# A change to a kernel

A Trainium2 kernel in Tile for eight cores. Each change is traced through the code before it is run; then its result is given, and at the end why.

## The inputs

From the reference program:

~~~python
kernel_name = 'mk_prb_d1_jaxref_r4_2d4126'
~~~

The reference program's inputs, by name, type and shape, before any split over the cores:

~~~text
L0_attn_x: bfloat16 [8, 512, 256]
L0_attn_W_q: bfloat16 [256, 256]
L0_attn_b_q: bfloat16 [256]
L0_attn_W_k: bfloat16 [256, 256]
L0_attn_b_k: bfloat16 [256]
L0_attn_W_v: bfloat16 [256, 256]
L0_attn_b_v: bfloat16 [256]
L0_attn_W_o: bfloat16 [256, 256]
L0_attn_b_o: bfloat16 [256]
L0_attn_rel_k_table: bfloat16 [5, 16]
L0_attn_rel_v_table: bfloat16 [5, 16]
L0_ffn_W_r: bfloat16 [256, 256]
L0_ffn_W_k: bfloat16 [256, 256]
L0_ffn_W_v: bfloat16 [256, 256]
L0_ffn_mu_r: bfloat16 [256]
L0_ffn_mu_k: bfloat16 [256]
~~~

## The kernel

This version passes the check below.

~~~python
import math
import ml_dtypes
import numpy as np
import concourse.replica_groups as rg
from concourse import bass, mybir
from concourse.libnrt import PhysicalAddress
ET = mybir.EngineType
AF = mybir.ActivationFunctionType
ALU = mybir.AluOpType
BF = mybir.dt.bfloat16
F32 = mybir.dt.float32
NCORES = 8
NJ = 4
LIMIT = 41472.0
ORDER = """
warm bn0 mab ag0 sq0 bn1 rc0 ag1 xn0 sq1 tbl tr0 rc1 xn1 eT0 tr1 bn2 mask KB1 bn3 K0 xb0 eT1 Q0 ag3 ag2 eK0 K1
rs2 qA0 QB1 Q1 eK1 qB0 D0 eQ1 D1 SC0 vb qA1 V0 xn3 E0 qB1 xb1 SC1 xn2 misc eV0 tr2 qf0 E1 SC2 emisc eT2 R QB2
pdA1 KB2 M0 E2 Q2 gR pdA0 SC3 eQ2 wtr M1 E3 SC4 abr0 K2 sQ1 dgA abr1 E4 rvd xb2 eK2 SC5 AV0 M3 abrs AV1 E5 wtk
pdB1 rr00 qA2 rr01 sk1 peA abk0 qB2 rr10 abk1 th0 rr11 pdB0 M5 abks pem SC6 sk0 th1 sQ0 SC7 ma0 E6 kk00 ma1
xb3 kk01 E7 dgB mm1 ek0 SC8 V2 peB E8 M7 SC9 eV2 gmm E9 SC10 M4 gr1 M8 kk10 mm0 E10 kk11 SC11 ek1 M9 wtv M6
E11 md0 ewv SC12 nr0 gtr kv1 nm0 E12 M2 ma2 SC13 eF1 AV4 AV3 E13 mm2 SC14 ma3 ot0 gr2 AV5 AV2 E14 md1 mm3 ifV
kv0 nr1 SC15 eO0 pz0 M12 SC16 nm1 E15 eF0 pj0 AV8 AV11 E16 AV7 M13 yo0 AV6 SC17 X0 ot1 AV9 E17 M16 AV10 eO1
md2 SC18 nr2 pz1 pj1 nm2 M17 E18 SC19 yo1 ot2 pz2 AV13 X1 eO2 E19 AV12 AV18 pj2 AV14 AV15 yo2 md30 AV17 X2
md31 nr30 AV19 nm30 AV16 nr31 nm31 ot30 pz3 eO30 ot31 eO31 pj30 pj31 yo3 X3
"""
NC_ = 128 + 8 + 2 + 2
def input_shard_spec():
    return {"L0_attn_x": (("core_a", "core_b", "hbm"), None, None)}
def _consts():
    c = np.zeros((128, NC_), np.float32)
    p = np.arange(128)
    c[p, p] = 1.0
    c[p, 128 + p // 16] = 1.0
    c[:, 136] = (p // 16) % 2 == 0
    c[:, 137] = (p // 16) % 2 == 1
    c[0, 138:140] = -1.0
    c[1, 138] = 1.0
    c[2, 139] = 1.0
    return c.astype(ml_dtypes.bfloat16)
def _addr(arm, rank):
    base = arm.logical - arm.logical % NCORES
    return PhysicalAddress.from_phys(rg.logical_to_physical_core_id(base + rank, trn_type="TRN2"))
def kernel(tc, ins, outs):
    nc = tc.nc
    x, out = ins["L0_attn_x"], outs[0]
    W = {k: ins["L0_attn_W_" + k] for k in "qkvo"}
    B = {k: ins["L0_attn_b_" + k] for k in "qkvo"}
    FW = {k: ins["L0_ffn_W_" + k] for k in "rkv"}
    mu = {k: ins["L0_ffn_mu_" + k] for k in "rk"}
    rk, rv = ins["L0_attn_rel_k_table"], ins["L0_attn_rel_v_table"]
    cdram = nc.inline_tensor(_consts(), name="kconsts")
    V, S, G, T = nc.vector, nc.scalar, nc.gpsimd, nc.tensor
    with (
        tc.sbuf_pool(name="sb", bufs=1) as sb,
        tc.psum_pool(name="pss", bufs=2) as pss,
        tc.psum_pool(name="pso", bufs=1) as pso,
        tc.psum_pool(name="psm", bufs=3) as psm,
        tc.manual_schedule(),
    ):
        def tl(shape, name, dt=BF):
            return sb.tile(shape, dt, name=name)
        def pm(shape, name, dt=F32):
            return psm.tile(shape, dt, name=name, tag="m")
        every = [tl([128, NCORES, 256], f"every{j}") for j in range(NJ)]
        Y = [tl([128, 256], f"y{j}") for j in range(NJ)]
        X = tl([128, 4, 256], "X")
        cst = tl([128, NC_], "cst")
        rows = tl([1, 2, 256], "rows")
        bvb, bob, rvb = tl([128, 256], "bvb"), tl([128, 256], "bob"), tl([128, 48], "rvb")
        rkrep = tl([5, 8, 16], "rkrep")
        w = {k: tl([128, 2, 256], "w" + k) for k in "qkvo"}
        fw = {k: tl([128, 2, 256], "fw" + k) for k in "rkv"}
        ident, b8, D = cst[:, 0:128], cst[:, 128:136], cst[0:5, 138:140]
        xv = x[0].rearrange("(j p) c -> p j c", p=128)
        def ld(e, t, src):
            e.dma_start(out=t, in_=src)
        def wsrc(a):
            return a[:, :].rearrange("(a p) d -> p a d", p=128)
        def row(e, i, src):
            ld(e, rows[:, i], src[:].unsqueeze(0))
        ones = tl([128, 512], "ones")
        bqk = tl([128, 2, 2, 128], "bqk")
        V.memset(bqk[:], 0.0)
        S.preload_act_table_set("sqrt_and_others")
        ld(nc.sync, X[:, 0], xv[:, 0])
        ld(nc.scalar, cst[:], cdram[:, :])
        ld(nc.sync, X[:, 1], xv[:, 1])
        ld(nc.sync, w["k"][:], wsrc(W["k"]))
        ld(nc.sync, w["q"][:], wsrc(W["q"]))
        ld(nc.sync, X[:, 2:4], xv[:, 2:4])
        ld(G, bqk[0:1, 1].rearrange("p a b -> p (a b)"), B["k"][:].unsqueeze(0))
        ld(G, bqk[0:1, 0].rearrange("p a b -> p (a b)"), B["q"][:].unsqueeze(0))
        ld(G, bqk[1:2, 1].rearrange("p a (h d) -> p (a h) d", d=16), rk[0:1, :].unsqueeze(1).to_broadcast([1, 16, 16]))
        ld(nc.sync, w["v"][:], wsrc(W["v"]))
        ld(nc.sync, bvb[:], B["v"][:].unsqueeze(0).to_broadcast([128, 256]))
        ld(nc.sync, rvb[:], rv[0:3, :].rearrange("r d -> (r d)").unsqueeze(0).to_broadcast([128, 48]))
        ld(nc.sync, bob[:], B["o"][:].unsqueeze(0).to_broadcast([128, 256]))
        ld(nc.sync, fw["r"][:], wsrc(FW["r"]))
        ld(nc.sync, fw["k"][:], wsrc(FW["k"]))
        row(nc.sync, 0, mu["r"])
        row(nc.sync, 1, mu["k"])
        ld(nc.sync, rkrep[:], rk[:, :].unsqueeze(1).to_broadcast([5, 8, 16]))
        ld(nc.sync, fw["v"][:], wsrc(FW["v"]))
        wov = W["o"][:, :].rearrange("(t g r) d -> t r g d", t=2, g=2)
        for t in range(2):
            ld(nc.sync, w["o"][64 * t : 64 * t + 64], wov[t])
        with tc.collective(
            replica_groups=[list(range(NCORES))], shared_outs=[e[:] for e in every], sems=NJ
        ) as cc:
            xnT = tl([128, 2, 514], "xnT")
            KT = tl([128, 2, 514], "KT")
            QAB = tl([128, 2, 2, 512], "QAB")
            VV = tl([128, 4, 2, 16, 17], "VV")
            maskA = tl([128, 2, 256], "maskA")
            eps = tl([128, 1], "eps", F32)
            vb = tl([128, 16, 16], "vb")
            nhalf = tl([128, 2], "nhalf", F32)
            okm = tl([128, 2, 128], "okm", mybir.dt.uint16)
            rvd = tl([128, 2, 17], "rvd")
            OT = tl([128, 4, 2, 128], "OT")
            warm = tl([128, 512], "warm")
            V.memset(warm[:], 0.0)
            V.memset(ones[:], 1.0)
            V.memset(eps[:], 1e-5)
            G.memset(nhalf[:], -0.5)
            G.memset(xnT[:, :, 0:2], 0.0)
            G.memset(KT[:, :, 0:2], 0.0)
            G.memset(VV[:, :, 1, :, 16:17], 1.0)
            G.memset(VV[0:1, 0, 0], 0.0)
            G.memset(rvd[:, :, 16:17], 0.0)
            G.memset(okm[:], 1)
            G.memset(OT[:], 0.0)
            def warmup(n):
                ps = pss.tile([128, 2, 512], F32, name="pswarm", tag="s")
                for i in range(n):
                    T.matmul(ps[:, i % 2], lhsT=warm[:, 0:128], rhs=warm[:], start=True, stop=True, skip_group_check=True)
            st = tl([128, 4, 6], "st", F32)
            mv = tl([128, 4, 2], "mv", F32)
            ve = tl([128, 4], "ve", F32)
            rstd = tl([128, 4], "rstd", F32)
            nmr = tl([128, 4], "nmr", F32)
            xn = tl([128, 4, 256], "xn")
            def stats(j):
                V.bn_stats(st[:, j], X[:, j])
                V.bn_aggr(mv[:, j], st[:, j])
            def rs(j0, n):
                s = slice(j0, j0 + n)
                G.tensor_scalar(ve[:, s], mv[:, s, 1], 1e-5, None, ALU.add)
                G.tensor_tensor(rstd[:, s], ve[:, s], nhalf[:, 0:n], ALU.pow)
            def rs_act(j):
                S.activation(ve[:, j : j + 1], mv[:, j, 1:2], AF.Sqrt, bias=eps[:])
            def xnorm(j):
                V.tensor_scalar(xn[:, j], X[:, j], mv[:, j, 0:1], rstd[:, j : j + 1], ALU.subtract, ALU.mult)
            def xnorm_act(j):
                G.tensor_scalar(nmr[:, j : j + 1], mv[:, j, 0:1], rstd[:, j : j + 1], -1.0, ALU.mult, ALU.mult)
                S.activation(xn[:, j], X[:, j], AF.Identity, bias=nmr[:, j : j + 1], scale=rstd[:, j : j + 1])
            psT_ = {}
            def tr(j0, n):
                ps = psT_[j0] = pm([128, 2, n * 128], "psT", BF)
                for j in range(j0, j0 + n):
                    for c in range(2):
                        T.transpose(
                            ps[:, c, 128 * (j - j0) : 128 * (j - j0) + 128], xn[:, j, 128 * c : 128 * c + 128], ident
                        )
            def eT(j0, n):
                V.tensor_copy(xnT[:, :, 2 + 128 * j0 : 2 + 128 * (j0 + n)], psT_[j0][:])
            mAB = tl([128, 2], "mAB", F32)
            def qk_bias(nm, j0, n):
                qk_tile(nm, j0, n)
                for t in range(2):
                    T.matmul(
                        ps_[nm, j0][:, t], lhsT=bqk[:, "qk".index(nm), t], rhs=ones[:, 0 : 128 * n],
                        start=(t == 0), stop=False, skip_group_check=True,
                    )
            def qk_mm(nm, j0, n):
                ps = ps_[nm, j0]
                for t in range(2):
                    for c in range(2):
                        T.matmul(
                            ps[:, t], lhsT=w[nm][:, c, 128 * t : 128 * t + 128],
                            rhs=xnT[:, c, 2 + 128 * j0 : 2 + 128 * (j0 + n)],
                            start=False, stop=(c == 1), skip_group_check=True,
                        )
            Qf = tl([128, 2, 512], "Qf")
            ps_ = {}
            def qk_tile(nm, j0, n):
                if j0 == 0:
                    if "qk0" not in ps_:
                        ps_["qk0"] = pss.tile([128, 2, 512], F32, name="psqk0", tag="s")
                    ps_[nm, j0] = ps_["qk0"][:, "kq".index(nm), 0:256].rearrange("p (a b) -> p a b", a=2)
                else:
                    ps_[nm, j0] = pm([128, 2, 128 * n], "ps" + nm)[:]
            def qk_pe(nm, j0, n):
                if j0 == 0:
                    qk_bias(nm, j0, n)
                qk_mm(nm, j0, n)
            def ev_k(j0, n):
                s = slice(2 + 128 * j0, 2 + 128 * (j0 + n))
                V.tensor_copy(KT[:, :, s], ps_["k", j0])
            def ev_q(j0, n):
                s = slice(128 * j0, 128 * (j0 + n))
                V.tensor_copy(Qf[:, :, s], ps_["q", j0])
            def q_a(j0, n):
                s = slice(128 * j0, 128 * (j0 + n))
                V.tensor_tensor(QAB[:, 0, :, s], Qf[:, :, s], maskA[:, :, 0 : 128 * n], ALU.mult)
            def q_b(j0, n):
                s = slice(128 * j0, 128 * (j0 + n))
                V.tensor_tensor(QAB[:, 1, :, s], Qf[:, :, s], QAB[:, 0, :, s], ALU.subtract)
            U = [(0, 0, 0), (0, 0, 1)]
            U += [(1, 1, 0), (1, 1, 1), (0, 1, 0), (0, 1, 1)]
            U += [(k, 2, t) for k in (2, 1, 0) for t in range(2)]
            U += [(k, 3, t) for t in range(2) for k in (3, 2, 0, 1)]
            PT = {u: tl([128, 8, 128], f"PT{u[0]}{u[1]}{u[2]}") for u in U}
            pst_ = {}
            def score(u):
                k, j, gp = u
                ps = pss.tile([128, 2, 2, 256], F32, name="pssc", tag="s")
                for t in range(2):
                    for b in range(2):
                        r = 64 * gp + 32 * b
                        T.matmul(
                            ps[:, b, t],
                            lhsT=KT[r : r + 32, t, 2 + 128 * k : 130 + 128 * k],
                            rhs=QAB[r : r + 32, :, t, 128 * j : 128 * j + 128],
                            start=True, stop=True, skip_group_check=True,
                        )
                pst_[u] = ps
            def expu(u):
                k, j, gp = u
                S.activation(
                    PT[u][:].rearrange("p h q -> p (h q)"), pst_[u][:].rearrange("p b t x -> p (b t x)"), AF.Exp, scale=0.25
                )
            def maskp(u):
                k, j, gp = u
                if k == j:
                    G.affine_select(
                        PT[u][:], PT[u][:], [[0, 8], [1, 128]], ALU.is_ge, 0.0, base=-2, channel_multiplier=-1
                    )
                elif k == j - 1:
                    a = PT[u][96:128, :, 0:1]
                    G.affine_select(a, a, [[0, 8], [0, 1]], ALU.is_ge, 0.0, base=30, channel_multiplier=-1)
            po = {}
            def av(u):
                k, j, gp = u
                first = j not in po
                if first:
                    po[j] = pso.tile([128, 272], F32, name="po", tag="o")
                for t in range(2):
                    for b in range(2):
                        for e in range(2):
                            h = 8 * gp + 4 * t + 2 * b + e
                            T.matmul(
                                po[j][:, 17 * h : 17 * h + 17], lhsT=PT[u][:, 4 * b + 2 * t + e],
                                rhs=VV[:, k, 1, h], start=(first and t + b + e == 0), stop=False,
                                skip_group_check=True,
                            )
            def av_md(j, gp=None):
                hs = slice(0, 16) if gp is None else slice(8 * gp, 8 * gp + 8)
                for m in range(2):
                    T.matmul(
                        po[j][:, 17 * hs.start : 17 * hs.stop], lhsT=ident,
                        rhs=md[:, j, m, hs].rearrange("p h d -> p (h d)"),
                        start=False, stop=(m == 1), skip_group_check=True,
                    )
            def hperm(a):
                return a.rearrange("p (t g r) -> p g t r", t=2, g=2)
            def vproj(jp):
                ps = ps_["v", jp] = pm([128, 2, 256], "psv")
                for jj in range(2):
                    j = 2 * jp + jj
                    for c in range(2):
                        T.matmul(
                            ps[:, jj], lhsT=xnT[:, c, 2 + 128 * j : 130 + 128 * j], rhs=hperm(w["v"][:, c]),
                            start=(c == 0), stop=(c == 1),
                        )
            def eV(jp):
                ps = ps_["v", jp]
                V.tensor_tensor(
                    VV[:, 2 * jp : 2 * jp + 2, 1, :, 0:16], ps[:].rearrange("p j (h d) -> p j h d", d=16),
                    vb[:].unsqueeze(1).to_broadcast([128, 2, 16, 16]), ALU.add,
                )
                j0 = 2 * jp
                nc.sync.dma_start(out=VV[1:128, j0 : j0 + 2, 0], in_=VV[0:127, j0 : j0 + 2, 1])
                lo = max(j0, 1)
                nc.sync.dma_start(out=VV[0:1, lo : j0 + 2, 0], in_=VV[127:128, lo - 1 : j0 + 1, 1])
            rd = tl([128, 6], "rd", F32)
            R = tl([128, 2, 8], "R")
            def misc_b():
                ps = ps_["misc"] = pm([128, 8], "psmisc")
                T.matmul(ps[:, 0:2], lhsT=rkrep[:].rearrange("r h d -> r (h d)"), rhs=D, start=True, stop=True)
                for wi in range(2):
                    for c in range(2):
                        T.matmul(
                            ps[:, 2 + 2 * wi + c : 3 + 2 * wi + c], lhsT=rows[:, wi, 128 * c : 128 * c + 128],
                            rhs=ones[0:1, 0:1], start=True, stop=True,
                        )
            def e_misc():
                V.tensor_copy(rd[:], ps_["misc"][:, 0:6])
            def mk_R():
                for m in range(2):
                    G.tensor_scalar(R[:, m], b8, rd[:, m : m + 1], None, ALU.mult)
            pd = tl([128, 2, 2, 512], "pd")
            pe = tl([128, 4, 2, 16], "pe")
            md = tl([128, 4, 2, 16, 17], "md")
            def pdm(hf, m):
                s = slice(256 * hf, 256 * hf + 256)
                V.tensor_tensor(
                    pd[:, m, :, s], Qf[:, :, s], KT[:, :, 1 + m + 256 * hf : 257 + m + 256 * hf], ALU.mult
                )
            def diag_j(ps, s, first=True):
                for t in range(2):
                    o = ps.rearrange("p m (g t r) -> p t m g r", g=2, t=2)[:, t]
                    T.matmul(
                        o, lhsT=Qf[:, t, s], rhs=R[:].rearrange("p m (g r) -> p m g r", g=2), start=(first and t == 0), stop=False,
                        skip_group_check=True,
                    )
                    for m in range(2):
                        T.matmul(o[:, m], lhsT=pd[:, m, t, s], rhs=b8, start=False, stop=True, skip_group_check=True)
            def diag_pe(hf):
                ps = ps_["pst", hf] = pm([128, 2, 2, 16], "pst")
                for jj in range(2):
                    j = 2 * hf + jj
                    diag_j(ps[:, jj], slice(128 * j, 128 * j + 128), jj == 0)
            def pexp(hf):
                S.activation(pe[:, 2 * hf : 2 * hf + 2], ps_["pst", hf][:], AF.Exp, scale=0.25)
            def md_add(j):
                V.tensor_tensor(md[:, j], VV[:, j], rvd[:].unsqueeze(2).to_broadcast([128, 2, 16, 17]), ALU.add)
            def md_mul(j):
                G.tensor_tensor(md[:, j], md[:, j], pe[:, j].unsqueeze(3).to_broadcast([128, 2, 16, 17]), ALU.mult)
            rl = tl([128, 4, 16], "rl", F32)
            On = tl([128, 4, 16, 16], "On")
            def pov(j):
                return po[j][:].rearrange("p (h d) -> p h d", d=17)
            def nrec(j, hs):
                V.reciprocal(rl[:, j, hs], pov(j)[:, hs, 16])
            def nmul(j, hs):
                V.tensor_tensor(
                    On[:, j, hs], pov(j)[:, hs, 0:16],
                    rl[:, j, hs].unsqueeze(2).to_broadcast([128, hs.stop - hs.start, 16]), ALU.mult,
                )
            def ot(j, cs):
                ps = ps_["ot", j, cs[0]] = pm([128, len(cs), 128], "pot", BF)
                for i, c in enumerate(cs):
                    T.transpose(ps[:, i], On[:, j, 8 * c : 8 * c + 8, :].rearrange("p h d -> p (h d)"), ident)
            def eO(j, cs):
                n = len(cs)
                V.copy_predicated(OT[:, j, cs[0] : cs[0] + n], okm[:, 0:n], ps_["ot", j, cs[0]][:])
            py = {}
            xb = tl([128, 4, 256], "xb")
            def xbias(j):
                G.tensor_tensor(xb[:, j], X[:, j], bob[:], ALU.add)
            def proj0(j):
                py[j] = pm([128, 256], "py")
                T.matmul(py[j][:], lhsT=ident, rhs=xb[:, j], start=True, stop=False)
            def proj(j, cs):
                for c in cs:
                    T.matmul(py[j][:], lhsT=OT[:, j, c], rhs=w["o"][:, c], start=False, stop=(c == 1))
            def yout(j):
                V.tensor_tensor(Y[j][:], py[j][:], F[:, j], ALU.add)
            ov = out[:, :, :].rearrange("b (j p) c -> j p b c", p=128)
            def exchange(j):
                for arm in tc.SwitchCoreId(engines=[ET.Pool, ET.SP], n=128):
                    rank = arm.logical % NCORES
                    root = _addr(arm, 0)
                    if rank != 0:
                        mask = rg.get_dma_mask_from_physical(arm.pa.phys, root.phys)
                        cc.remote_dma(
                            every[j][:, rank, :], Y[j][:], remote_sem=cc.sems[j],
                            pid=root.pnc, routing_id=root.rid, dma_engine_mask=mask,
                        )
                    else:
                        if j == 0:
                            cc.wait_entry_barrier(synchronizes=[])
                        n = 0
                        for r in range(1, NCORES):
                            src = _addr(arm, r)
                            n += bin(rg.get_dma_mask_from_physical(src.phys, arm.pa.phys)).count("1")
                        nc.sync.dma_start(out=ov[j][:, 0], in_=Y[j][:])
                        cc.wait_inc(cc.sems[j], n, acquire=[every[j][:]])
                        nc.sync.dma_start(out=ov[j][:, 1:8], in_=every[j][:, 1:8])
            AB = tl([128, 2, 2, 2, 256], "AB")
            wvT = tl([128, 2, 256], "wvT")
            th = tl([128, 4, 256], "th")
            ka = tl([128, 2, 512], "ka")
            kr = tl([128, 2, 512], "kr")
            F = tl([128, 4, 256], "F")
            def wtr(nm):
                ps = ps_["w", nm] = pm([128, 2, 256], "pswt", BF)
                for a in range(2):
                    for c in range(2):
                        T.transpose(ps[:, c, 128 * a : 128 * a + 128], fw[nm][:, a, 128 * c : 128 * c + 128], ident)
            def e_wv():
                V.tensor_scalar(wvT[:], ps_["w", "v"][:], 0.5, None, ALU.mult)
            def abm(nm, c):
                wi = "rk".index(nm)
                V.tensor_scalar(
                    AB[:, wi, 0, c], ps_["w", nm][:, c], rd[:, 2 + 2 * wi + c : 3 + 2 * wi + c], None, ALU.mult
                )
            def abs_(nm):
                wi = "rk".index(nm)
                V.tensor_tensor(AB[:, wi, 1], ps_["w", nm][:], AB[:, wi, 0], ALU.subtract)
            CP = [(0, 0), (1, 0), (0, 1), (1, 1)]
            def ffn_r(jp, jj):
                if jj == 0:
                    ps_["r", jp] = pm([128, 2, 256], "psr")
                ps = ps_["r", jp]
                if True:
                    j = 2 * jp + jj
                    for i, (c, pv) in enumerate(CP):
                        T.matmul(
                            ps[:, jj], lhsT=xnT[:, c, 2 - pv + 128 * j : 130 - pv + 128 * j], rhs=AB[:, 0, pv, c],
                            start=(i == 0), stop=(i == 3),
                        )
            def th_(jp):
                S.activation(th[:, 2 * jp : 2 * jp + 2], ps_["r", jp][:], AF.Tanh, scale=0.5)
            def ffn_k(dch, hf):
                if hf == 0:
                    ps_["kk", dch] = pm([128, 512], "psk")
                ps = ps_["kk", dch]
                for i, (c, pv) in enumerate(CP[2 * hf : 2 * hf + 2], 2 * hf):
                    T.matmul(
                        ps[:], lhsT=AB[:, 1, pv, c, 128 * dch : 128 * dch + 128], rhs=xnT[:, c, 2 - pv : 514 - pv],
                        start=(i == 0), stop=(i == 3),
                    )
            def e_k(dch):
                ps = ps_["kk", dch][:]
                V.tensor_scalar(kr[:, dch], ps, 0.0, None, ALU.max)
                V.tensor_tensor(ka[:, dch], kr[:, dch], kr[:, dch], ALU.mult)
            def ffn_v(jp):
                ps = ps_["kv", jp] = pm([128, 2, 256], "pskv")
                for jj in range(2):
                    j = 2 * jp + jj
                    for dch in range(2):
                        T.matmul(
                            ps[:, jj], lhsT=ka[:, dch, 128 * j : 128 * j + 128], rhs=wvT[:, dch],
                            start=(dch == 0), stop=(dch == 1),
                        )
            def eF(jp):
                V.scalar_tensor_tensor(
                    F[:, 2 * jp : 2 * jp + 2], th[:, 2 * jp : 2 * jp + 2], 1.0, ps_["kv", jp][:], ALU.add, ALU.mult
                )
            def vbias():
                for t in range(2):
                    G.tensor_tensor(
                        vb[:].rearrange("p (g t r) d -> p g t r d", g=2, t=2)[:, :, t],
                        bvb[:].rearrange("p (t g r d) -> p t g r d", t=2, g=2, d=16)[:, t],
                        rvb[:, 0:16].unsqueeze(1).unsqueeze(1).to_broadcast([128, 2, 4, 16]), ALU.add,
                    )
            def rvdiff():
                G.tensor_tensor(
                    rvd[:, :, 0:16], rvb[:, 16:48].rearrange("p (m d) -> p m d", m=2),
                    rvb[:, 0:16].unsqueeze(1).to_broadcast([128, 2, 16]), ALU.subtract,
                )
            def qf0():
                G.tensor_tensor(Qf[:, :, 0:128], QAB[:, 0, :, 0:128], QAB[:, 1, :, 0:128], ALU.add)
            sqk = tl([128, 2, 2, 512], "sqk")
            R2 = tl([128, 16], "R2")
            red = tl([128, 3], "red")
            m3 = tl([1, 3], "m3", F32)
            bound = tl([1, 1], "bound", F32)
            safe = tl([1, 1], "safe", mybir.dt.int32)
            def sq_k(t):
                G.tensor_tensor(sqk[:, 1, t], KT[:, t, 2:514], KT[:, t, 2:514], ALU.mult)
            def sq_q(t):
                V.tensor_tensor(sqk[:, 0, t], Qf[:, t], Qf[:, t], ALU.mult)
            def g_rel():
                r = R[:].rearrange("p m h -> p (m h)")
                V.tensor_tensor(R2[:], r, r, ALU.mult)
            def g_norms():
                ps = ps_["gn"] = pm([128, 3, 4, 16], "psgn")
                T.matmul(
                    ps[:, 2], lhsT=ones[:, 0:128], rhs=R2[:].unsqueeze(1).to_broadcast([128, 4, 16]),
                    start=True, stop=True, skip_group_check=True,
                )
                for i in range(2):
                    for t in range(2):
                        for j in range(4):
                            T.matmul(
                                ps[:, i, j, 8 * t : 8 * t + 8], lhsT=sqk[:, i, t, 128 * j : 128 * j + 128], rhs=b8,
                                start=False, stop=True, skip_group_check=True,
                            )
            def g_max():
                V.tensor_reduce(red[:], ps_["gn"][:].rearrange("p a j h -> p a (j h)"), mybir.AxisListType.X, ALU.max)
            scr_ = {}
            def g_tr():
                scr_["t"] = pm([128, 512], "psgt")
                ps = ps_["gt"] = scr_["t"][0:1, 0:384].rearrange("p (a k) -> p a k", a=3)
                for i in range(3):
                    T.matmul(
                        ps[:, i], lhsT=red[:, i : i + 1], rhs=ident, start=(i == 0), stop=True, skip_group_check=True
                    )
            def g_flag():
                V.tensor_reduce(m3[:], ps_["gt"], mybir.AxisListType.X, ALU.max)
                V.scalar_tensor_tensor(bound[:], m3[:, 1:2], m3[:, 2:3], m3[:, 0:1], ALU.add, ALU.mult)
                V.tensor_scalar(safe[:], bound[:], LIMIT, None, ALU.is_le)
            def slow_path():
                dsc, Z, ebase = tl([128, 2, 16], "dsc", F32), tl([128, 514], "Z", F32), tl([128, 514], "ebase", F32)
                mx, ls, P = tl([128, 1], "mx", F32), tl([128, 1], "ls", F32), tl([128, 512], "Pslow")
                PTs, dv, o1 = tl([128, 4, 128], "PTs"), tl([128, 2, 16], "dv", F32), tl([128, 16], "o1", F32)
                o2, b8f, qm = tl([128, 16, 16], "o2"), tl([128, 8], "b8f", F32), tl([128, 128], "qm")
                vj, nm = tl([128, 2, 16, 17], "vj"), tl([128, 896], "nmask", F32)
                scr = scr_["t"]
                G.memset(ebase[:], math.e)
                G.memset(nm[:], 0.0)
                G.affine_select(nm[:], nm[:], [[-1, 896]], ALU.is_ge, -1e30, base=382, channel_multiplier=1)
                G.tensor_copy(b8f[:], b8)
                with tc.For_i(0, 4, 1, hint_engines=(), name="slowj") as j:
                    s = bass.ds(j * 128, 128)
                    ps = scr[:, 0:32].rearrange("p (m h) -> p m h", m=2)
                    diag_j(ps, s)
                    V.tensor_copy(dsc[:], ps)
                    V.tensor_copy(vj[:], VV[:, bass.ds(j, 1)].rearrange("p j m h d -> p (j m) h d"))
                    with tc.If(j == 0):
                        V.memset(dsc[0:1, 0], -1e30)
                    V.tensor_tensor(
                        vj[:, :, :, 0:16], vj[:, :, :, 0:16],
                        rvd[:, :, 0:16].unsqueeze(2).to_broadcast([128, 2, 16, 16]), ALU.add,
                    )
                    with tc.For_i(0, 4, 1, hint_engines=(), name="slowh") as r2:
                        for g in range(2):
                            for t in range(2):
                                h0 = 8 * g + 4 * t
                                hd = bass.ds(r2 + h0, 1)
                                V.tensor_scalar(qm[:], Qf[:, t, s], b8f[:, bass.ds(r2 + 4 * g, 1)], None, ALU.mult)
                                T.matmul(scr[:], lhsT=qm[:], rhs=KT[:, t, 2:514], start=True, stop=True)
                                V.scalar_tensor_tensor(
                                    Z[:, 0:512], scr[:], 0.25, nm[:, bass.ds(384 - j * 128, 512)], ALU.mult, ALU.add
                                )
                                V.tensor_scalar(
                                    Z[:, 512:514], dsc[:, :, hd].rearrange("p m h -> p (m h)"), 0.25, None, ALU.mult
                                )
                                V.tensor_reduce(mx[:], Z[:], mybir.AxisListType.X, ALU.max)
                                V.tensor_scalar(Z[:], Z[:], mx[:], None, ALU.subtract)
                                G.tensor_tensor(Z[:], ebase[:], Z[:], ALU.pow)
                                V.tensor_reduce(ls[:], Z[:], mybir.AxisListType.X, ALU.add)
                                V.reciprocal(ls[:], ls[:])
                                V.tensor_scalar(Z[:], Z[:], ls[:], None, ALU.mult)
                                V.tensor_copy(P[:], Z[:, 0:512])
                                for k in range(4):
                                    ks = slice(128 * k, 128 * k + 128)
                                    T.matmul(
                                        scr[:, ks], lhsT=P[:, ks], rhs=ident, start=(k == 0), stop=True,
                                        skip_group_check=True,
                                    )
                                V.tensor_copy(PTs[:].rearrange("p k q -> p (k q)"), scr[:])
                                pa = scr[:, 0:16]
                                for k in range(4):
                                    T.matmul(
                                        pa, lhsT=PTs[:, k],
                                        rhs=VV[:, k, 1, hd, 0:16].rearrange("p h d -> p (h d)"), start=(k == 0), stop=(k == 3),
                                    )
                                V.tensor_copy(dv[:], vj[:, :, hd, 0:16].rearrange("p m h d -> p m (h d)"))
                                V.scalar_tensor_tensor(o1[:], dv[:, 0], Z[:, 512:513], pa, ALU.mult, ALU.add)
                                V.scalar_tensor_tensor(
                                    o2[:, hd].rearrange("p h d -> p (h d)"), dv[:, 1], Z[:, 513:514], o1[:], ALU.mult, ALU.add
                                )
                    for c in range(2):
                        T.matmul(
                            scr[:, 128 * c : 128 * c + 128], lhsT=o2[:, 8 * c : 8 * c + 8].rearrange("p h d -> p (h d)"),
                            rhs=ident, start=(c == 0), stop=True, skip_group_check=True,
                        )
                    V.tensor_copy(OT[:, bass.ds(j, 1)].rearrange("p j c q -> p (j c q)"), scr[:, 0:256])
                G.memset(okm[:], 0)
            def guard():
                r = nc.values_load(
                    safe[:], min_val=0, max_val=1, skip_runtime_bounds_check_because="a comparison writes it: 0 or 1",
                )
                with tc.If(r != 1, preferred_fallthrough_block=True, name="slow"):
                    slow_path()
            def dummy(n):
                ps = pm([128, 512], "psdum")
                for i in range(n):
                    T.matmul(ps[:], lhsT=warm[:, 0:128], rhs=warm[:], start=True, stop=True, skip_group_check=True)
            allh = slice(0, 16)
            hh = (slice(0, 8), slice(8, 16))
            def qmask0(e):
                def f():
                    S.activation(QAB[:, e, :, 0:128], ps_["q", 0], AF.Copy, scale=mAB[:, e : e + 1])
                return f
            ops = {
                "warm": lambda: warmup(7),
                "mab": lambda: V.tensor_copy(mAB[:], cst[:, 136:138]),
                "tbl": lambda: S.preload_act_table_set("exp_and_others"),
                "mask": lambda: G.tensor_scalar(
                    maskA[:], ones[:].rearrange("p (a b) -> p a b", a=2), mAB[:, 0:1], None, ALU.mult
                ),
                "rs2": lambda: rs(2, 2),
                "vb": vbias, "rvd": rvdiff, "misc": misc_b, "emisc": e_misc, "R": mk_R, "qf0": qf0,
                "dgA": lambda: diag_pe(0), "dgB": lambda: diag_pe(1), "peA": lambda: pexp(0), "peB": lambda: pexp(1),
                "pem": lambda: G.memset(pe[0:1, 0, 0], 0.0),
                "wtr": lambda: wtr("r"), "wtk": lambda: wtr("k"), "wtv": lambda: wtr("v"), "ewv": e_wv,
                "abrs": lambda: abs_("r"), "abks": lambda: abs_("k"),
                "qA0": qmask0(0), "qB0": qmask0(1),
                "qA1": lambda: q_a(1, 1), "qB1": lambda: q_b(1, 1), "qA2": lambda: q_a(2, 2), "qB2": lambda: q_b(2, 2),
            }
            def add(name, fn, *a):
                ops[name] = lambda: fn(*a)
            for j in range(4):
                add(f"bn{j}", V.bn_stats, st[:, j], X[:, j])
                add(f"ag{j}", V.bn_aggr, mv[:, j], st[:, j])
                add(f"xn{j}", xnorm, j)
                add(f"ma{j}", md_add, j)
                add(f"mm{j}", md_mul, j)
                add(f"pz{j}", proj0, j)
                add(f"xb{j}", xbias, j)
                add(f"yo{j}", yout, j)
                add(f"X{j}", exchange, j)
            for j in range(3):
                add(f"md{j}", av_md, j)
                add(f"nr{j}", nrec, j, allh)
                add(f"nm{j}", nmul, j, allh)
                add(f"ot{j}", ot, j, [0, 1])
                add(f"eO{j}", eO, j, [0, 1])
                add(f"pj{j}", proj, j, [0, 1])
            for g in range(2):
                add(f"md3{g}", av_md, 3, g)
                add(f"nr3{g}", nrec, 3, hh[g])
                add(f"nm3{g}", nmul, 3, hh[g])
                add(f"ot3{g}", ot, 3, [g])
                add(f"eO3{g}", eO, 3, [g])
                add(f"pj3{g}", proj, 3, [g])
                add(f"sq{g}", rs_act, g)
                add(f"rc{g}", V.reciprocal, rstd[:, g : g + 1], ve[:, g : g + 1])
                add(f"abr{g}", abm, "r", g)
                add(f"abk{g}", abm, "k", g)
                add(f"V{2 * g}", vproj, g)
                add(f"eV{2 * g}", eV, g)
                add(f"pdA{g}", pdm, 0, g)
                add(f"pdB{g}", pdm, 1, g)
                for h in range(2):
                    add(f"kk{g}{h}", ffn_k, g, h)
                    add(f"rr{g}{h}", ffn_r, g, h)
                add(f"ek{g}", e_k, g)
                add(f"th{g}", th_, g)
                add(f"kv{g}", ffn_v, g)
                add(f"eF{g}", eF, g)
            for i, (j, n) in enumerate([(0, 1), (1, 1), (2, 2)]):
                add(f"tr{i}", tr, j, n)
                add(f"eT{i}", eT, j, n)
                for c in "kq":
                    add(f"{c.upper()}{i}", qk_pe, c, j, n)
                if j:
                    for c in "kq":
                        add(f"{c.upper()}B{i}", qk_bias, c, j, n)
                add(f"eK{i}", ev_k, j, n)
                add(f"eQ{i}", ev_q, j, n)
            for i, u in enumerate(U):
                add(f"SC{i}", score, u)
                add(f"E{i}", expu, u)
                add(f"M{i}", maskp, u)
                add(f"AV{i}", av, u)
            for t in range(2):
                add(f"sk{t}", sq_k, t)
                add(f"sQ{t}", sq_q, t)
            ops.update(gR=g_rel, gmm=g_norms, gr1=g_max, gtr=g_tr, gr2=g_flag, ifV=guard)
            for i in range(10):
                add(f"D{i}", dummy, 1)
            for name in ORDER.split():
                ops[name]()
~~~

## The check

Each version is built for the chip and then run in the instruction-level simulator with its race detector on. The run must end, and the outputs must be finite and agree with the reference within bounds. A version can fail by a data race, a semaphore race, a deadlock, NaN or inf, wrong values, a read of memory that it has not written, or a refusal by the build. The simulator fills memory that was never written with NaN and refuses most reads of bytes that still belong to an earlier tile. Tile gives a tile its slot at its first write; tiles of one tag take their slots in the order in which the code first writes them, while other ready work may be reordered; a deadlock over slots is found when the kernel is built.

## Change 1, to the kernel above

~~~diff
--- before.py
+++ after.py
@@ -13,15 +13,15 @@
 NJ = 4
 LIMIT = 41472.0
 ORDER = """
-warm bn0 mab ag0 sq0 bn1 rc0 ag1 xn0 sq1 tbl tr0 rc1 xn1 eT0 tr1 bn2 mask KB1 bn3 K0 xb0 eT1 Q0 ag3 ag2 eK0 K1
-rs2 qA0 QB1 Q1 eK1 qB0 D0 eQ1 D1 SC0 vb qA1 V0 xn3 E0 qB1 xb1 SC1 xn2 misc eV0 tr2 qf0 E1 SC2 emisc eT2 R QB2
-pdA1 KB2 M0 E2 Q2 gR pdA0 SC3 eQ2 wtr M1 E3 SC4 abr0 K2 sQ1 dgA abr1 E4 rvd xb2 eK2 SC5 AV0 M3 abrs AV1 E5 wtk
-pdB1 rr00 qA2 rr01 sk1 peA abk0 qB2 rr10 abk1 th0 rr11 pdB0 M5 abks pem SC6 sk0 th1 sQ0 SC7 ma0 E6 kk00 ma1
-xb3 kk01 E7 dgB mm1 ek0 SC8 V2 peB E8 M7 SC9 eV2 gmm E9 SC10 M4 gr1 M8 kk10 mm0 E10 kk11 SC11 ek1 M9 wtv M6
-E11 md0 ewv SC12 nr0 gtr kv1 nm0 E12 M2 ma2 SC13 eF1 AV4 AV3 E13 mm2 SC14 ma3 ot0 gr2 AV5 AV2 E14 md1 mm3 ifV
-kv0 nr1 SC15 eO0 pz0 M12 SC16 nm1 E15 eF0 pj0 AV8 AV11 E16 AV7 M13 yo0 AV6 SC17 X0 ot1 AV9 E17 M16 AV10 eO1
-md2 SC18 nr2 pz1 pj1 nm2 M17 E18 SC19 yo1 ot2 pz2 AV13 X1 eO2 E19 AV12 AV18 pj2 AV14 AV15 yo2 md30 AV17 X2
-md31 nr30 AV19 nm30 AV16 nr31 nm31 ot30 pz3 eO30 ot31 eO31 pj30 pj31 yo3 X3
+warm bn0 mab ag0 sq0 bn1 rc0 ag1 xn0 sq1 tbl bcol rc1 tr0 xn1 eT0 tr1 bn2 mask K0 bn3 Q0 xb3 eT1 ag2 ebc eK0
+Q1 vb V0 ag3 qA0 eQ1 D0 rs2 qB0 eV0 K1 SC0 eK1 SC1 xb0 E0 qA1 misc xn3 qB1 rvd wtv qf0 emisc xn2 E1 gR SC2
+R ewv tr2 M0 pdA1 E2 SC3 eT2 pdA0 Q2 M1 ma0 E3 xd SC4 dgA E4 M2 eQ2 K2 xmr1 SC5 peA M4 wtk qA2 pem E5 M3 AV0
+AV1 eK2 wtr qB2 V2 mm0 ewr ewk SC6 xmr0 SC7 sk1 E6 md0 xmk0 rr00 rr10 nr0 E7 rr11 pdB1 M5 M6 SC8 nm0 rr01 xmk1
+th1 AV4 AV2 eV2 M7 th0 SC9 AV5 E8 ma1 AV3 kk10 sQ1 sk0 kk11 sQ0 kk00 E9 ek1 SC10 kk01 M8 E10 gmm mm1 pdB0 SC11
+ek0 dgB M9 E11 SC12 xb1 md1 ma2 xb2 kv1 peB gr1 E12 ma3 SC13 mm2 eF1 kv0 E13 nr1 SC14 M12 eF0 gtr E14 ot0 nm1
+SC15 gr2 pz0 M13 AV8 mm3 E15 AV10 AV11 ifV AV9 AV6 ot1 AV7 md2 eO0 SC16 eO1 pj0 nr2 E16 SC17 nm2 pz1 yo0 pj1
+AV13 E17 X0 yo1 ot2 M16 SC18 eO2 pz2 AV15 E18 pj2 M17 SC19 X1 yo2 AV16 E19 AV14 X2 AV12 md30 md31 AV17 nr30
+AV18 nm30 AV19 nr31 nm31 ot30 pz3 eO30 ot31 eO31 pj30 pj31 yo3 X3
 """
 NC_ = 128 + 8 + 2 + 2
 def input_shard_spec():
@@ -79,8 +79,8 @@
         def row(e, i, src):
             ld(e, rows[:, i], src[:].unsqueeze(0))
         ones = tl([128, 512], "ones")
-        bqk = tl([128, 2, 2, 128], "bqk")
-        V.memset(bqk[:], 0.0)
+        bq = tl([128, 2, 128], "bq")
+        V.memset(bq[:], 0.0)
         S.preload_act_table_set("sqrt_and_others")
         ld(nc.sync, X[:, 0], xv[:, 0])
         ld(nc.scalar, cst[:], cdram[:, :])
@@ -88,9 +88,7 @@
         ld(nc.sync, w["k"][:], wsrc(W["k"]))
         ld(nc.sync, w["q"][:], wsrc(W["q"]))
         ld(nc.sync, X[:, 2:4], xv[:, 2:4])
-        ld(G, bqk[0:1, 1].rearrange("p a b -> p (a b)"), B["k"][:].unsqueeze(0))
-        ld(G, bqk[0:1, 0].rearrange("p a b -> p (a b)"), B["q"][:].unsqueeze(0))
-        ld(G, bqk[1:2, 1].rearrange("p a (h d) -> p (a h) d", d=16), rk[0:1, :].unsqueeze(1).to_broadcast([1, 16, 16]))
+        ld(G, bq[0:1].rearrange("p a b -> p (a b)"), B["q"][:].unsqueeze(0))
         ld(nc.sync, w["v"][:], wsrc(W["v"]))
         ld(nc.sync, bvb[:], B["v"][:].unsqueeze(0).to_broadcast([128, 256]))
         ld(nc.sync, rvb[:], rv[0:3, :].rearrange("r d -> (r d)").unsqueeze(0).to_broadcast([128, 48]))
@@ -165,22 +163,31 @@
             def eT(j0, n):
                 V.tensor_copy(xnT[:, :, 2 + 128 * j0 : 2 + 128 * (j0 + n)], psT_[j0][:])
             mAB = tl([128, 2], "mAB", F32)
-            def qk_bias(nm, j0, n):
+            def qk_mm(nm, j0, n):
+                biased = nm == "q" and j0 == 0
                 qk_tile(nm, j0, n)
-                for t in range(2):
-                    T.matmul(
-                        ps_[nm, j0][:, t], lhsT=bqk[:, "qk".index(nm), t], rhs=ones[:, 0 : 128 * n],
-                        start=(t == 0), stop=False, skip_group_check=True,
-                    )
-            def qk_mm(nm, j0, n):
                 ps = ps_[nm, j0]
                 for t in range(2):
+                    if biased:
+                        T.matmul(
+                            ps[:, t], lhsT=bq[:, t], rhs=ones[:, 0 : 128 * n], start=(t == 0), stop=False,
+                            skip_group_check=True,
+                        )
                     for c in range(2):
                         T.matmul(
                             ps[:, t], lhsT=w[nm][:, c, 128 * t : 128 * t + 128],
                             rhs=xnT[:, c, 2 + 128 * j0 : 2 + 128 * (j0 + n)],
-                            start=False, stop=(c == 1), skip_group_check=True,
-                        )
+                            start=(not biased and c == 0 and t == 0), stop=(c == 1), skip_group_check=True,
+                        )
+            bcol = tl([128, 2], "bcol", F32)
+            def bcol_pe():
+                ps = ps_["bcol"] = pm([128, 2], "psbc")
+                for t in range(2):
+                    T.matmul(
+                        ps[:, t : t + 1], lhsT=bq[:, t], rhs=ones[:, 0:1], start=(t == 0), stop=True, skip_group_check=True
+                    )
+            def e_bcol():
+                V.tensor_copy(bcol[:], ps_["bcol"][:])
             Qf = tl([128, 2, 512], "Qf")
             ps_ = {}
             def qk_tile(nm, j0, n):
@@ -191,15 +198,15 @@
                 else:
                     ps_[nm, j0] = pm([128, 2, 128 * n], "ps" + nm)[:]
             def qk_pe(nm, j0, n):
-                if j0 == 0:
-                    qk_bias(nm, j0, n)
                 qk_mm(nm, j0, n)
             def ev_k(j0, n):
                 s = slice(2 + 128 * j0, 2 + 128 * (j0 + n))
                 V.tensor_copy(KT[:, :, s], ps_["k", j0])
             def ev_q(j0, n):
                 s = slice(128 * j0, 128 * (j0 + n))
-                V.tensor_copy(Qf[:, :, s], ps_["q", j0])
+                V.tensor_tensor(
+                    Qf[:, :, s], ps_["q", j0], bcol[:].unsqueeze(2).to_broadcast([128, 2, 128 * n]), ALU.add
+                )
             def q_a(j0, n):
                 s = slice(128 * j0, 128 * (j0 + n))
                 V.tensor_tensor(QAB[:, 0, :, s], Qf[:, :, s], maskA[:, :, 0 : 128 * n], ALU.mult)
@@ -378,7 +385,9 @@
                         nc.sync.dma_start(out=ov[j][:, 0], in_=Y[j][:])
                         cc.wait_inc(cc.sems[j], n, acquire=[every[j][:]])
                         nc.sync.dma_start(out=ov[j][:, 1:8], in_=every[j][:, 1:8])
-            AB = tl([128, 2, 2, 2, 256], "AB")
+            wT = tl([128, 2, 2, 256], "wT")
+            xd = tl([128, 2, 512], "xd")
+            xm = tl([128, 2, 2, 512], "xm")
             wvT = tl([128, 2, 256], "wvT")
             th = tl([128, 4, 256], "th")
             ka = tl([128, 2, 512], "ka")
@@ -391,37 +400,30 @@
                         T.transpose(ps[:, c, 128 * a : 128 * a + 128], fw[nm][:, a, 128 * c : 128 * c + 128], ident)
             def e_wv():
                 V.tensor_scalar(wvT[:], ps_["w", "v"][:], 0.5, None, ALU.mult)
-            def abm(nm, c):
+            def e_w(nm):
+                V.tensor_copy(wT[:, "rk".index(nm)], ps_["w", nm][:])
+            def xdiff():
+                V.tensor_tensor(xd[:], xnT[:, :, 2:514], xnT[:, :, 1:513], ALU.subtract)
+            def xmix(nm, c):
                 wi = "rk".index(nm)
-                V.tensor_scalar(
-                    AB[:, wi, 0, c], ps_["w", nm][:, c], rd[:, 2 + 2 * wi + c : 3 + 2 * wi + c], None, ALU.mult
-                )
-            def abs_(nm):
-                wi = "rk".index(nm)
-                V.tensor_tensor(AB[:, wi, 1], ps_["w", nm][:], AB[:, wi, 0], ALU.subtract)
-            CP = [(0, 0), (1, 0), (0, 1), (1, 1)]
+                V.scalar_tensor_tensor(
+                    xm[:, wi, c], xd[:, c], rd[:, 2 + 2 * wi + c : 3 + 2 * wi + c], xnT[:, c, 1:513], ALU.mult, ALU.add
+                )
             def ffn_r(jp, jj):
                 if jj == 0:
                     ps_["r", jp] = pm([128, 2, 256], "psr")
-                ps = ps_["r", jp]
-                if True:
-                    j = 2 * jp + jj
-                    for i, (c, pv) in enumerate(CP):
-                        T.matmul(
-                            ps[:, jj], lhsT=xnT[:, c, 2 - pv + 128 * j : 130 - pv + 128 * j], rhs=AB[:, 0, pv, c],
-                            start=(i == 0), stop=(i == 3),
-                        )
+                s = slice(256 * jp + 128 * jj, 256 * jp + 128 * jj + 128)
+                for c in range(2):
+                    T.matmul(ps_["r", jp][:, jj], lhsT=xm[:, 0, c, s], rhs=wT[:, 0, c], start=(c == 0), stop=(c == 1))
             def th_(jp):
                 S.activation(th[:, 2 * jp : 2 * jp + 2], ps_["r", jp][:], AF.Tanh, scale=0.5)
-            def ffn_k(dch, hf):
-                if hf == 0:
+            def ffn_k(dch, c):
+                if c == 0:
                     ps_["kk", dch] = pm([128, 512], "psk")
-                ps = ps_["kk", dch]
-                for i, (c, pv) in enumerate(CP[2 * hf : 2 * hf + 2], 2 * hf):
-                    T.matmul(
-                        ps[:], lhsT=AB[:, 1, pv, c, 128 * dch : 128 * dch + 128], rhs=xnT[:, c, 2 - pv : 514 - pv],
-                        start=(i == 0), stop=(i == 3),
-                    )
+                T.matmul(
+                    ps_["kk", dch][:], lhsT=wT[:, 1, c, 128 * dch : 128 * dch + 128], rhs=xm[:, 1, c],
+                    start=(c == 0), stop=(c == 1),
+                )
             def e_k(dch):
                 ps = ps_["kk", dch][:]
                 V.tensor_scalar(kr[:, dch], ps, 0.0, None, ALU.max)
@@ -584,12 +586,12 @@
                 "mask": lambda: G.tensor_scalar(
                     maskA[:], ones[:].rearrange("p (a b) -> p a b", a=2), mAB[:, 0:1], None, ALU.mult
                 ),
-                "rs2": lambda: rs(2, 2),
+                "bcol": bcol_pe, "ebc": e_bcol, "rs2": lambda: rs(2, 2),
                 "vb": vbias, "rvd": rvdiff, "misc": misc_b, "emisc": e_misc, "R": mk_R, "qf0": qf0,
                 "dgA": lambda: diag_pe(0), "dgB": lambda: diag_pe(1), "peA": lambda: pexp(0), "peB": lambda: pexp(1),
                 "pem": lambda: G.memset(pe[0:1, 0, 0], 0.0),
                 "wtr": lambda: wtr("r"), "wtk": lambda: wtr("k"), "wtv": lambda: wtr("v"), "ewv": e_wv,
-                "abrs": lambda: abs_("r"), "abks": lambda: abs_("k"),
+                "ewr": lambda: e_w("r"), "ewk": lambda: e_w("k"), "xd": xdiff,
                 "qA0": qmask0(0), "qB0": qmask0(1),
                 "qA1": lambda: q_a(1, 1), "qB1": lambda: q_b(1, 1), "qA2": lambda: q_a(2, 2), "qB2": lambda: q_b(2, 2),
             }
@@ -621,8 +623,8 @@
                 add(f"pj3{g}", proj, 3, [g])
                 add(f"sq{g}", rs_act, g)
                 add(f"rc{g}", V.reciprocal, rstd[:, g : g + 1], ve[:, g : g + 1])
-                add(f"abr{g}", abm, "r", g)
-                add(f"abk{g}", abm, "k", g)
+                add(f"xmr{g}", xmix, "r", g)
+                add(f"xmk{g}", xmix, "k", g)
                 add(f"V{2 * g}", vproj, g)
                 add(f"eV{2 * g}", eV, g)
                 add(f"pdA{g}", pdm, 0, g)
@@ -639,9 +641,6 @@
                 add(f"eT{i}", eT, j, n)
                 for c in "kq":
                     add(f"{c.upper()}{i}", qk_pe, c, j, n)
-                if j:
-                    for c in "kq":
-                        add(f"{c.upper()}B{i}", qk_bias, c, j, n)
                 add(f"eK{i}", ev_k, j, n)
                 add(f"eQ{i}", ev_q, j, n)
             for i, u in enumerate(U):
~~~

### Trace

1. Hunks in the diff's order.
- `ORDER`: the whole issue order is rewritten; new names `bcol ebc xd xmr* xmk* ewr ewk`, and `abr* abk* abrs abks KB* QB* D1` go.
- `bqk` becomes `bq` [128,2,128]; the loads of the k bias and of `rk[0]` go.
- `qk_bias` is folded into `qk_mm`, for q at j0=0 only; `bcol_pe`/`e_bcol` are new and use tag "m".
- `qk_pe` and `ev_q`: the bias of later q blocks is added on VectorE.
- `AB` is replaced by `wT`, `xd`, `xm`.
- `e_w`, `xdiff`, `xmix`, `ffn_r`, `ffn_k` are rewritten.
- The `ops` registrations follow.

2. Does dropping the k bias and `rk[0]` change values? Both were added to every key column of KT, so each score of a query gained the same q·(bk+rk0). The banded scores use the same KT through `pd`, and `R` carries only the differences, since `D` has -1 in row 0 and +1 in rows 1 and 2. A softmax ignores a constant per query. The columns `KT[:, :, 0:2]` are zero; the missing key of the first row is cancelled by `pem`. Values are unchanged up to rounding. The guard takes its norms from the same KT.

3. `qk_mm` start flags. K0 writes bank 0 of `psqk0`, Q0 bank 1.
- K0: t=0,c=0 starts; t=0,c=1 adds; t=1,c=0 has start False, in columns 128..255. The Trainium skill's PSUM page states that the first start clears the bits of the whole 2 KiB bank, so t=1,c=0 overwrites and c=1 adds.
- Q0: the bias at t=0 starts, c=0 and c=1 add; the bias at t=1 finds clear bits and overwrites, then two adds.
- K2/Q2: [128,2,256] fp32 is 2048 bytes, one bank, with the same pattern.

The groups are sound.

4. `bcol`: lhsT is `bq[:, t]` (row 0 the bias, rows 1 to 127 zero from `V.memset(bq[:], 0.0)`), rhs is `ones[:, 0:1]`, giving a [128,1] column. t=1 lands on a column with a clear bit. `ebc` copies it, and it precedes `eQ1` in `ORDER`. `eQ0` does not appear, so block 0 is not biased twice: `qf0` rebuilds it from QAB. VectorE's `ev_q` has one PSUM input and one SBUF input, which is legal.

5. Time mixing: `xd` = x(t) - x(t-1), and `xm` = xd·mu + x(t-1), equal to mu·x + (1-mu)·x(t-1), as AB computed. `xnT[:, :, 1:513]` starts at column 1, memset to zero on GpSimd. `xd` comes after `eT2`, `xmr1` and the others after `emisc` and `xd`. `ewr`, `ewk` precede `rr00` and `kk10`. `rr00` starts per jj; jj=0 is complete before jj=1 starts, so the cleared bits cost nothing.

6. Slots of tag "m" (three), in first-write order: psbc, tr0, tr1, Q1, V0, D0, K1, misc, wtv, tr2, Q2, dgA, K2, wtk, wtr, V2, rr0, rr1, kk1, kk0, gmm, dgB, kv1, kv0, gtr, ot0, pz0, ot1, pz1, ot2, pz2, ot30, pz3, ot31. It is enough if each finds the tile three before it finished:
- Q1: `ebc` is earlier in the list.
- K1: `eQ1` is earlier.
- wtk: `eQ2`; wtr: `peA`; V2: `eK2`; all are earlier.
- kk10: `eV2`; kk00: `th0`; gmm: `th1`; these are earlier.
- gtr: `peB`; ot1: the psgt tile, whose last use is `ifV`; these are earlier.

Tag "o": AV4 follows `nm0`, AV8 follows `nm1`, AV13 follows `nm2`. No cycle appears over slots.

7. Since every name in `ORDER` is called in turn, producers must precede consumers in that list. The attention masks: M2 to M5 precede AV2 to AV5; M6 to M9 precede AV6 to AV11; M12, M13, M16, M17 precede AV12 to AV19. `xb0..3` precede `pz0..3`, `sk*`/`sQ*` precede `gmm`, and `rvd` and `eV0` precede `ma0`.

8. The remaining chain is the relative-key one: `misc`, `emisc`, `R`, `gR`. The old list had `emisc eT2 R QB2` and two lines' worth later `Q2 gR pdA0`. The new list reads `qA1 misc xn3 qB1 rvd wtv qf0 emisc xn2 E1 gR SC2` and then, on the next line, `R ewv tr2`. So `gR` is called before `R`.

9. What does `gR` touch? `g_rel` has `r = R[:].rearrange("p m h -> p (m h)")` and `V.tensor_tensor(R2[:], r, r, ALU.mult)`: VectorE reads all 16 columns of the tile `R` on 128 partitions. Who writes `R`? Only `mk_R`, with `G.tensor_scalar(R[:, m], b8, rd[:, m : m + 1], None, ALU.mult)` for m=0 and 1, under the name `R`. No memset covers `R`; the allocation `R = tl([128, 2, 8], "R")` writes nothing. `diag_j` only reads it, later, at `dgA`.

10. Can the read be ordered after the write regardless? Dependencies are traced in the order of calls. At `gR` there is no earlier write of `R` to depend on; the later GpSimd write becomes a write that follows the read, and must wait for VectorE's read. So no schedule that keeps the traced dependencies reads valid bytes. As Tile gives a tile its slot at its first write, `R` does not even have one when it is read. This is certain, on every core.

11. Would it matter downstream? `R2` feeds `g_norms`, then `red`, `bound` and `safe`, so NaN could follow, but the unwritten read comes first. `dgA` itself comes after `R` and reads good data.

12. Weighing: the algebra, PSUM flags, slots and mixing all close. One order fault stands: `gR` reads `R` before its only writer. The forecast is a failure by a read of memory that was never written, ahead of any NaN in the norms.

Verdict before the run: it reads memory that it has not written, or goes out of bounds (chance of passing: 4 in 100).

### Result

The version read memory that it had not written, or went out of bounds.

~~~text
concourse.bass_interp.WorkerFailure: Worker process crashed during simulation: 1 (exit code 1), 2 (exit code 1), 3 (exit code 1), 4 (exit code 1), 5 (exit code 1), 6 (exit code 1), 7 (exit code 1), 8 (exit code 1)
Worker 1 raised RuntimeError: Attempt to read data for sbuf tensor R_209 (id: 71) accessed memory that's uninitialized
(The other workers' errors are in this exception's `raised`, and on stderr.)
~~~

## Trying a fix

Steps 8 to 10 found it: the message's uninitialized `R_209` (id: 71) is the SBUF tile `R`, read by `g_rel` under `gR` before `mk_R` writes it. Worker 1 reports it, and all eight workers crash. The repair moves `gR` behind `R`.

~~~diff
--- before.py
+++ after.py
@@ -15,6 +15,6 @@
 ORDER = """
 warm bn0 mab ag0 sq0 bn1 rc0 ag1 xn0 sq1 tbl bcol rc1 tr0 xn1 eT0 tr1 bn2 mask K0 bn3 Q0 xb3 eT1 ag2 ebc eK0
-Q1 vb V0 ag3 qA0 eQ1 D0 rs2 qB0 eV0 K1 SC0 eK1 SC1 xb0 E0 qA1 misc xn3 qB1 rvd wtv qf0 emisc xn2 E1 gR SC2
-R ewv tr2 M0 pdA1 E2 SC3 eT2 pdA0 Q2 M1 ma0 E3 xd SC4 dgA E4 M2 eQ2 K2 xmr1 SC5 peA M4 wtk qA2 pem E5 M3 AV0
+Q1 vb V0 ag3 qA0 eQ1 D0 rs2 qB0 eV0 K1 SC0 eK1 SC1 xb0 E0 qA1 misc xn3 qB1 rvd wtv qf0 emisc xn2 E1 SC2
+R gR ewv tr2 M0 pdA1 E2 SC3 eT2 pdA0 Q2 M1 ma0 E3 xd SC4 dgA E4 M2 eQ2 K2 xmr1 SC5 peA M4 wtk qA2 pem E5 M3 AV0
 AV1 eK2 wtr qB2 V2 mm0 ewr ewk SC6 xmr0 SC7 sk1 E6 md0 xmk0 rr00 rr10 nr0 E7 rr11 pdB1 M5 M6 SC8 nm0 rr01 xmk1
 th1 AV4 AV2 eV2 M7 th0 SC9 AV5 E8 ma1 AV3 kk10 sQ1 sk0 kk11 sQ0 kk00 E9 ek1 SC10 kk01 M8 E10 gmm mm1 pdB0 SC11
~~~

`emisc`, `R`, `gR`, `gmm` now stand in producer order, so both halves of `R` are written before VectorE squares them. The move adds no tile and changes no slot order; VectorE only waits for a GpSimd write whose own input `rd` comes earlier. A recount of the other names finds no second early read. What remains is a fault hidden in values or in a race. Chance of passing: 90 in 100.

The patched version passed the check.

The run confirms that moving `gR` behind `R` removes the unwritten read, and that no other fault stops the version in the check; it does not show the order on a chip, where the patched version was not run. The patch cures the fault: the read now has the producer that it needs. It gives up no part of the change; VectorE only has to wait there for the GpSimd write.

## Why change 1 failed

The rule, no read of unwritten memory, comes from the check. Tile orders a read only after writes already issued, so the list itself must name `R` before `gR`. The old list did, which protected the same two lines. By the code a chip would compute `R2`, hence `bound` and `safe`, from leftover bytes, so the overflow guard would choose its path on garbage (not run).

The trace in hindsight. Steps 8 to 10 decided it.

Step 7 is false in "M12, M13, M16, M17 precede AV12 to AV19": `AV13` stands before `M16` and `M17`, and `AV15` before `M17`. Each masked block's own mask still precedes its own `AV`, so nothing breaks. Step 8 is false in "two lines' worth later": in the old list `gR` stands on the very next line, the seventh name after `R`.

Step 10's remark that `R` lacks a slot when read goes beyond what the run shows; the message shows that the build went through and that the simulator met the read as one of an SBUF tensor.

The first result settles the read only. The patched version keeps the bias, flag, slot and mixing changes and passed, so those doubts close in the simulator too.

To carry over. When a change rewrites an issue list that is executed name by name, check for each read that every name which writes the bytes it needs stands before it, small side chains such as `R` and `gR` included. A memset called earlier keeps bytes from being unwritten, but a read that comes too soon then takes the memset's value instead of the producer's.
